# A change to a kernel

A Trainium2 kernel in raw Bass. Each change is traced through the code before it is run; then its result is given, and at the end why.

## The inputs

From the reference program:

~~~python
kernel_name = 'mk_conv_seq_d2_conv_nhwc512_r4_d6e3ec'
~~~

The reference program's inputs, by name, type and shape:

~~~text
x: float32 [8, 32, 32, 128]
L0_conv_ln_scale: float32 [128]
L0_conv_ln_bias: float32 [128]
L0_conv_w_qkv: float32 [128, 384]
L0_conv_b_qkv: float32 [384]
L0_conv_w_out: float32 [128, 128]
L0_conv_b_out: float32 [128]
L1_conv_Win: float32 [128, 128]
L1_conv_b_in: float32 [128]
L1_conv_Wq: float32 [128, 128]
L1_conv_Wk: float32 [128, 128]
L1_conv_Wv: float32 [128, 128]
L1_conv_g1: float32 [128]
L1_conv_be1: float32 [128]
L1_conv_g2: float32 [128]
L1_conv_be2: float32 [128]
L1_conv_Wf1: float32 [128, 256]
L1_conv_bf1: float32 [256]
L1_conv_Wf2: float32 [256, 128]
L1_conv_bf2: float32 [128]
L1_conv_Wout: float32 [128, 128]
L1_conv_bout: float32 [128]
~~~

## The kernel

This version passes the check below. Parts that the changes do not touch are left out, as marked.

~~~python
# ... lines 1 to 5 stand in the diff
T = SIDE * SIDE
TILES = T // P
HALF = 512
HEADS, HD = 8, 16
PAIRS = HEADS // 2
PARTS = 3
ROWS1 = PARTS * 2 * HD
MROW = PARTS * HD
STEPS = PAIRS * TILES
POOL = 4
GRID = SIDE // POOL
POS = GRID * GRID
TOPK = 16
FF = 2 * C
SCALE = HD ** -0.5
SAFE_SQUARES = 60 / SCALE * 2 / 1.02
# ... lines 22 to 61 stand in the diff
    fp32, f32r, bf16, i32 = mybir.dt.float32, mybir.dt.float32r, mybir.dt.bfloat16, mybir.dt.int32
    ALU = mybir.AluOpType
    ACT = mybir.ActivationFunctionType
    AX = mybir.AxisListType
# ... lines 66 to 69 left out
    with ExitStack() as ctx:
        def sb(name, shape, dt=fp32):
            return ctx.enter_context(nc.sbuf_tensor(name, shape, dt))
        def sem(name):
            return ctx.enter_context(nc.semaphore(name))
        wqkv_s, wo_s, win_s = sb("wqkv_s", [P, 3 * C]), sb("wo_s", [P, C]), sb("win_s", [P, C])
        wq1_s, wkv1_s, wf1_s = sb("wq1_s", [P, C]), sb("wkv1_s", [P, 2 * C]), sb("wf1_s", [P, FF])
        wk3 = sb("wk3", [P, PAIRS, PARTS, 2 * HD])
        wf2_s, wout_s = sb("wf2_s", [P, 2, C]), sb("wout_s", [P, C])
        cols = sb("cols", [P, 12])
        LNS, LNB, BQ, BK, G1, BE1, G2, BE2, BO, BF2 = (cols[:, i:i + 1] for i in (0, 1, 2, 3, 4, 5, 6, 7, 10, 11))
# ... lines 81 to 84 left out
        w2o = sb("w2o", [P, 2, C])
# ... lines 86 to 92 left out
        X, xn = sb("X", [P, TILES, C]), sb("xn", [P, TILES, C])
        xhT, xnT = sb("xhT", [P, T]), sb("xnT", [P, T])
        squares, head_mask_b = sb("squares", [P, 2, T], bf16), sb("head_mask_b", [P, 32], bf16)
        peak, prow, flag = sb("peak", [P, 1]), sb("prow", [1, 256]), sb("flag", [1, 1], i32)
        st0, ln0 = sb("st0", [P, TILES, 6]), [sb(f"ln0_{i}", [P, 8, TILES]) for i in range(2)]
        tokx_new, tokx = sb("tokx_new", [P, TILES, C]), sb("tokx", [P, TILES, C])
# ... lines 99 to 107 left out
        tok, tT, q1T = sb("tok", [P, TILES, C]), sb("tT", [P, T]), sb("q1T", [P, T])
        hT, that = sb("hT", [P, 2, T]), sb("that", [P, TILES, C])
        st1, ln1 = sb("st1", [P, TILES, 6]), sb("ln1", [P, 8, TILES])
# ... lines 111 to 123 left out
        E2T = hT[:, 1, :]
        Qt = q1h[:, 0:HALF].rearrange("p (j q) -> p j q", j=PAIRS)
        tok2T, tok2 = Y[:, :, :].rearrange("p t c -> p (t c)"), E2[:, :, :].rearrange("p (t g) k -> p t (g k)", t=TILES)
        k_ones = Y[0:1, :, :].rearrange("o t c -> o (t c)")
        S = ctx.enter_context(nc.psum_tensor("S", [P, 2, T], fp32))
        O = ctx.enter_context(nc.psum_tensor("O", [P, HALF], fp32))
        A = ctx.enter_context(nc.psum_tensor("A", [P, HALF], fp32))
        BC = [ctx.enter_context(nc.psum_tensor(f"BC{i}", [P, HALF], fp32)) for i in range(2)]
# ... lines 132 to 143 left out
        b_filled = [sem("b_filled"), sem("c_filled")]
        b_drained = [sem("b_drained"), sem("c_drained")]
        ln0_ready, xn_ready, that_ready = sem("ln0_ready"), sem("xn_ready"), sem("that_ready")
        before_done = sem("before_done")
        att_done = sem("att_done")
        after_done = sem("after_done")
# ... lines 150 to 153 left out
        stack_in = [sem(f"stack_in{j}") for j in range(PAIRS)]
# ... lines 155 to 173 left out
        def b_after(n, k):
            return b_turn_of[n, k] + 1
# ... lines 176 to 181 left out
        def wait_for_flag(eng, n):
            if n == 0:
                eng.wait_ge(first_dve, FIRST_FLAG)
            else:
                eng.wait_ge(a_drained, a_after(n, "flag", 0))
        block = ctx.enter_context(nc.Block())
        @block.sync
        def _(sp):
            def load_x(n):
                if n > 0:
                    sp.wait_ge(xn_ready, n)
                sp.dma_start(X[:, :, :], x_v[n]).then_inc(x_in, 16)
            def stack(n, j):
                if n > 0:
                    sp.wait_ge(scores_ready, 2 * STEPS * (n - 1) + 2 * TILES * (j + 1))
# ... lines 197 to 223 left out
            def stack1(n):
                for part, q in enumerate((q1h, q1h, q1l)):
                    if part == 0:
                        for h in range(2):
                            sp.wait_ge(b_drained[h], b_after(n, K_Q1 + h))
# ... lines 229 to 234 left out
            def attn_out(n, j):
                if j == 0 and n > 0:
                    for h in range(2):
                        sp.wait_ge(b_drained[h], b_after(n - 1, K_TOK + h))
                sp.wait_ge(on_ready, PAIRS * n + j + 1)
# ... lines 240 to 243 left out
            def store(n):
                for h in range(2):
                    sp.wait_ge(b_drained[h], b_after(n, K_OUT + h))
# ... lines 247 to 249 left out
            for group, loads in (
# ... lines 251 to 255 left out
                for dst, src in loads:
                    sp.dma_start(dst, src).then_inc(group, 16)
# ... lines 258 to 268 left out
            for dst, src in ((wq1_s[:, :], Wq), (wkv1_s[:, 0:C], Wk), (wkv1_s[:, C:2 * C], Wv), (wf1_s[:, :], Wf1),
# ... lines 270 to 272 left out
                sp.dma_start(dst, src).then_inc(weights_in, 16)
# ... lines 274 to 303 left out
            sp.wait_ge(out_done, 2 * 16 * IMAGES)
        @block.gpsimd
        def _(pool):
# ... lines 307 to 309 left out
            def step(n, ins):
                ins.then_inc(consts, 1)
                pool.wait_ge(consts, n)
# ... lines 313 to 327 left out
            def normalise(n):
                wait(ln0_ready, n + 1)
                if n == 1:
                    wait(first_filled, 2)
                else:
                    wait(a_filled, a_after(n - 1, "xn", 1))
                ln = ln0[n % 2]
                for t in range(TILES):
                    ins = pool.tensor_scalar(xn[:, t, :], X[:, t, :], ln[:, 0, t:t + 1], ln[:, 1, t:t + 1],
                                             ALU.subtract, ALU.mult)
                ins.then_inc(xn_ready, 1)
            def place_v(n, j):
                if n == 0:
                    wait(first_dve, 6)
                else:
                    wait(a_drained, a_after(n, "v", 1))
                    wait(pv_done, STEPS * (n - 1) + TILES * (j + 1))
# ... lines 345 to 347 left out
            def means_share(n):
                wait(fold_added, 3)
                wait(ln0_ready, n + 1)
                if n > 0:
                    wait(tokx_moved, n)
                for t in range(TILES):
                    ins = pool.tensor_scalar(tokx_new[:, t, :], win_sum[:, :], ln0[n % 2][:, 0, t:t + 1], None, ALU.mult)
                ins.then_inc(means_ready, 1)
            def square(n):
                wait(a_drained, a_after(n, "k", 1))
                for i, part in enumerate((qh, kh)):
                    ins = pool.tensor_tensor(squares[:, i, :], part[:, :].bitcast(fp32), part[:, :].bitcast(fp32), ALU.mult)
                ins.then_inc(squares_ready, 1)
            def q1_rest(n):
                for h in range(2):
                    wait(b_drained[h], b_after(n, K_Q1 + h))
# ... lines 364 to 369 left out
            def image(n):
                if n > 0:
                    place_v(n, 3)
                    wait(b_drained[1], b_after(n - 1, K_TOK + 1))
                    wait(a_drained, a_after(n, "tokx", 1))
# ... lines 375 to 386 left out
                if n + 2 < IMAGES:
                    normalise(n + 2)
                if n + 1 < IMAGES:
                    for j in range(3):
                        place_v(n + 1, j)
            for n in range(IMAGES):
                image(n)
            q1_rest(IMAGES - 1)
        @block.tensor
        def _(pe):
            def b_turn(n, k):
                if b_turn_of[n, k] > 0:
                    pe.wait_ge(b_drained[k % 2], b_turn_of[n, k])
                return BC[k % 2], b_filled[k % 2]
            def b_ready(n, k):
                pe.wait_ge(b_drained[k % 2], b_after(n, k))
            def a_turn(n, use, i):
                if a_turn_of[n, use, i] > 0:
                    pe.wait_ge(a_drained, a_turn_of[n, use, i])
            def sums_of_squares(bank, filled):
                for i in range(2):
                    for h in range(2):
                        r = 32 * (2 * i + h)
                        mm = pe.matmul(bank[r:r + 32, :], head_mask_b[:, :], squares[:, i, h * HALF:(h + 1) * HALF],
# ... lines 411 to 418 stand in the diff
                        mm = pe.transpose(A[:, t * P:(t + 1) * P], xn[:, 4 * h + t, :], ident[:, :])
                    mm.then_inc(a_filled, 1)
                if s in AT_Q + AT_K:
                    c, h = (0, AT_Q.index(s)) if s in AT_Q else (C, AT_K.index(s))
                    a_turn(n, "k" if c else "q", h)
                    pe.matmul(A[:, :], wqkv_s[:, c:c + C], half(xnT, h), start=True, stop=True).then_inc(a_filled, 1)
                if s in AT_V:
                    a_turn(n, "v", AT_V.index(s))
                    by_token(A, a_filled, [(xnT, wqkv_s[:, 2 * C:3 * C])], AT_V.index(s))
                if s in AT_TOKX:
                    a_turn(n, "tokx", AT_TOKX.index(s))
                    by_token(A, a_filled, [(xhT, win_s[:, :])], AT_TOKX.index(s))
                if s == AT_BOUND:
                    pe.wait_ge(squares_ready, n)
                    a_turn(n, "bound", 0)
                    sums_of_squares(A, a_filled)
                if s == AT_FLAG:
                    a_turn(n, "flag", 0)
                    pe.transpose(A[0:1, 0:P], peak[:, :], ident[:, :]).then_inc(a_filled, 1)
            def row_maxima(n):
                for j in range(PAIRS):
                    pe.wait_ge(stack_in[j], 32 + 16 * STACK_DMAS * (n + 1))
                if n > 0:
                    pe.wait_ge(probs_ready, 2 * STEPS * n)
                pe.sem_inc(pe_passed, 1)
                with pe.Fori(0, TILES) as t:
                    pe.wait_ge(tile_copied, TILES * n + t + 1)
                    for h in range(HEADS):
                        pe.wait_ge(max_drained, MAX_TILES * n + HEADS * t + h + 1)
                        r = 64 * (h % 2)
                        for c in range(2):
                            mm = pe.matmul(S[:, h % 2, c * HALF:(c + 1) * HALF], Qt[r:r + MROW, h // 2, :],
                                           Ks[r:r + MROW, h // 2, c * HALF:(c + 1) * HALF], start=True, stop=True)
                        mm.then_inc(max_filled, 1)
# ... lines 453 to 457 left out
            def scores(n, s, c):
# ... lines 459 to 464 left out
                for a in range(2):
                    head = slice(64 * a, 64 * a + MROW + 1)
                    mm = pe.matmul(S[:, c, a * HALF:(a + 1) * HALF], Ks[head, j, kb * P:(kb + 1) * P],
                                   Qs[head, j, c * HALF:(c + 1) * HALF], start=True, stop=True)
                mm.then_inc(scores_ready, 1)
            def weighted(n, s):
                j, kb = s // TILES, s % TILES
                pe.wait_ge(probs_ready, 2 * STEPS * n + 2 * s + 2)
                if kb == 0:
                    pe.wait_ge(va_ready, PAIRS * n + j + 1)
                    if n > 0 or j > 0:
                        pe.wait_ge(o_turned, PAIRS * n + j)
                for a in range(2):
                    for c in range(2):
                        r = 32 * (2 * a + c)
                        mm = pe.matmul(O[r:r + 32, :], Va[:, kb, 2 * j + a, :], Pr[:, (STEPS * n + s) % 3, c, a * HALF:(a + 1) * HALF],
                                       start=(kb == 0), stop=(kb == TILES - 1))
                mm.then_inc(pv_done, 1)
            def turn4(bank, filled, src, h):
                for t in range(4):
                    mm = pe.transpose(bank[:, t * P:(t + 1) * P], src[:, 4 * h + t, :], ident[:, :])
                mm.then_inc(filled, 1)
            def by_token(bank, filled, pairs, h):
                for t in range(4):
                    c = (4 * h + t) * P
                    for i, (lhs, w) in enumerate(pairs):
                        mm = pe.matmul(bank[:, t * P:(t + 1) * P], lhs[:, c:c + P], w, start=(i == 0),
# ... lines 492 to 512 stand in the diff
                        mm = pe.matmul(bank[0:ROWS1, j * POS:(j + 1) * POS], wk3[:, j, :, :].rearrange("p a b -> p (a b)"),
                                       pooled[:, :], start=True, stop=True)
                    mm.then_inc(filled, 1)
# ... lines 516 to 522 stand in the diff
                        pe.wait_ge(q1_stacked, 16 * STACK1_DMAS * (n + 1))
                    for h in range(2):
# ... lines 525 to 588 stand in the diff
            pe.wait_ge(consts, 2)
            for _ in range(WAKE):
                pe.matmul(FIRST[4][:, 0:P], ident[:, :], ident[:, :], start=True, stop=True)
            for h in range(2):
                pe.wait_ge(xn_ready if h else half_xn, 1)
                turn4(FIRST[6 + h], first_filled, xn, h)
# ... lines 595 to 601 left out
            pe.transpose(BC[0][:, 0:P], wo_s[:, :], ident[:, :])
            pe.transpose(BC[0][:, P:2 * P], wf2_s[:, 0, :], ident[:, :])
            pe.transpose(BC[0][:, 2 * P:3 * P], wf2_s[:, 1, :], ident[:, :]).then_inc(folded, 1)
# ... lines 605 to 607 left out
            pe.matmul(BC[1][:, 0:C], wT[:, 0, :], win_s[:, :], start=True, stop=True)
            pe.matmul(BC[1][:, C:2 * C], wT[:, 1, :], wout_s[:, :], start=True, stop=True)
            pe.matmul(BC[1][:, 2 * C:3 * C], wT[:, 2, :], wout_s[:, :], start=True, stop=True).then_inc(folded, 1)
            pe.matmul(BC[0][:, 0:C], vecB[:, 0, :], win_s[:, :], start=True, stop=True)
            pe.matmul(BC[0][:, C:2 * C], vecB[:, 1, :], wout_s[:, :], start=True, stop=True)
            pe.wait_ge(vsetup, 1)
            pe.matmul(BC[0][:, 2 * C:3 * C], all_ones[:, :], win_s[:, :], start=True, stop=True).then_inc(folded, 1)
# ... lines 615 to 623 left out
            def image(n):
                wait_for_flag(pe, n)
                pe.sem_inc(pe_passed, 1)
                with pe.If(pe.value_load(flag[0:1, 0:1], min_val=0, max_val=HEADS) > 0):
# ... lines 628 to 631 left out
                for s in range(STEPS):
# ... lines 633 to 637 left out
                    if n > 0:
                        before_tasks(n, STEPS + s)
                    if n + 1 < IMAGES:
                        before_tasks(n + 1, s)
                    if n > 1:
                        after_tasks(n - 2, STEPS + s)
                    if n > 0:
                        after_tasks(n - 1, s)
                weighted(n, STEPS - 2)
                weighted(n, STEPS - 1)
            image(0)
            pe.wait_ge(weights_in, 16 * WEIGHT_DMAS)
# ... lines 650 to 661 stand in the diff
            def drain_b(n, k):
                act.wait_ge(b_filled[k % 2], b_after(n, k))
                return BC[k % 2], b_drained[k % 2]
            def exps(n, s, c):
                g = STEPS * n + s
                act.wait_ge(scores_ready, 2 * g + c + 1)
                if c == 0 and g > 2:
# ... lines 669 to 705 stand in the diff
                        act.activation(hT[:, f, :], hT[:, f, :], ACT.Gelu).then_inc(gelu_ready, 1)
            act.wait_ge(fold_in, 16 * FOLD_DMAS)
# ... lines 708 to 720 left out
            act.activation(wT[:, :, :].rearrange("p a c -> p (a c)"), BC[0][:, 0:3 * P], ACT.Copy).then_inc(fold_copied, 1)
            for i, part in enumerate((qh, kh)):
                if i == 1:
                    act.wait_ge(folded, 2)
                    act.activation(wow[:, :], BC[1][:, 0:C], ACT.Copy)
                    act.activation(w2o[:, :, :].rearrange("p a c -> p (a c)"), BC[1][:, C:3 * C], ACT.Copy).then_inc(fold_copied, 1)
# ... lines 727 to 729 left out
            def image(n):
                for s in range(STEPS):
                    exps(n, s, 0)
                    exps(n, s, 1)
                    if n + 1 < IMAGES:
                        before_tasks(n + 1, s)
                    if n > 1:
                        after_tasks(n - 2, STEPS + s)
                    if n > 0:
                        after_tasks(n - 1, s)
            image(0)
# ... lines 741 to 748 stand in the diff
            def step(own, ins):
                ins.then_inc(own[0], 1)
                own[2] += 1
                dve.wait_ge(own[0], own[1] + own[2])
            def drain_a(n, use, i):
                dve.wait_ge(a_filled, a_after(n, use, i))
# ... lines 755 to 764 stand in the diff
                dve.tensor_tensor(v, v_e, v_o, ALU.add)
                step(own, dve.tensor_tensor(d, m_e, m_o, ALU.subtract))
                dve.tensor_scalar(mean, mean, 0.5, None, ALU.mult)
                dve.tensor_scalar(v, v, 1.0 / C, eps, ALU.mult, ALU.add)
                step(own, dve.scalar_tensor_tensor(out=w, in0=d, scalar=0.25, in1=d, op0=ALU.mult, op1=ALU.mult))
                step(own, dve.tensor_tensor(v, v, w, ALU.add))
                dve.tensor_scalar(w, v, -0.5, None, ALU.mult)
                step(own, dve.tensor_scalar(y.bitcast(i32), v.bitcast(i32), -0.5, RSQRT_MAGIC, ALU.mult, ALU.add))
                for k in range(3):
                    step(own, dve.tensor_tensor(g, y, y, ALU.mult))
                    step(own, dve.tensor_tensor(d, g, w, ALU.mult))
                    ins = dve.scalar_tensor_tensor(out=y, in0=d, scalar=1.5, in1=y, op0=ALU.add, op1=ALU.mult)
                    if k < 2:
                        step(own, ins)
                if deviation:
                    step(own, ins)
                    ins = dve.tensor_tensor(ln[:, 6, :], v, y, ALU.mult)
                ins.then_inc(ready, 1)
            def drain_tokx(bank, ln, h):
                for i in range(4):
                    t = 4 * h + i
                    ins = dve.scalar_tensor_tensor(out=tokx_new[:, t, :], in0=bank[:, i * C:(i + 1) * C],
                                                   scalar=ln[:, 6, t:t + 1], in1=tokx_new[:, t, :], op0=ALU.mult, op1=ALU.add)
                return ins
# ... lines 789 to 796 left out
            def bound(own, row):
# ... lines 798 to 803 left out
                return dve.tensor_scalar(flag[:, :], prow[:, 224:225], SAFE_SQUARES, None, ALU.is_gt)
            def before_tasks(n, s):
                if s in AT_Q + AT_K:
                    h = AT_Q.index(s) if s in AT_Q else AT_K.index(s)
                    if s == AT_Q[0]:
                        for j in range(PAIRS):
                            dve.wait_ge(stack_in[j], 32 + 16 * STACK_DMAS * n)
                    drain_a(n, "k" if s in AT_K else "q", h)
                    drain_qk(own_before, A[:, :], s in AT_K, h).then_inc(a_drained, 1)
                if s in AT_V:
                    dve.wait_ge(va_ready, PAIRS * n)
                    drain_a(n, "v", AT_V.index(s))
                    drain_v(A, AT_V.index(s)).then_inc(a_drained, 1)
                if s in AT_TOKX:
                    h = AT_TOKX.index(s)
                    dve.wait_ge(means_ready, n + 1)
                    drain_a(n, "tokx", h)
                    drain_tokx(A, ln0[n % 2], h).then_inc(a_drained, 1)
                if s == AT_BOUND:
                    drain_a(n, "bound", 0)
                    dve.tensor_reduce(peak[:, :], A[:, :], AX.X, ALU.max).then_inc(a_drained, 1)
                if s == AT_FLAG:
                    dve.wait_ge(mrow_in, 16 * HEADS * n)
                    drain_a(n, "flag", 0)
# ... lines 828 to 834 stand in the diff
                dve.sem_inc(dve_passed, 1)
                with dve.Fori(0, TILES) as t:
                    dve.wait_ge(max_filled, MAX_TILES * n + HEADS * t + 1)
                    for a in range(2):
                        head = slice(64 * a, 64 * a + MROW)
                        ins = dve.tensor_copy(Qt[head, :, :], Qs[head, :, bass.ds(t * P, P)].bitcast(fp32))
                    ins.then_inc(tile_copied, 1)
                    for h in range(HEADS):
                        dve.wait_ge(max_filled, MAX_TILES * n + HEADS * t + h + 2)
                        dve.tensor_reduce(mx[:, bass.ds(h * TILES + t, 1)], S[:, h % 2, :], AX.X, ALU.max)\
# ... lines 845 to 847 left out
            def divide_o(n, j):
                own = own_attention
                if n > 0 or j > 0:
                    dve.wait_ge(on_ready, PAIRS * n + j)
                dve.wait_ge(pv_done, STEPS * n + TILES * (j + 1))
                dve.transpose(OT[:, :, :].rearrange("p q e -> p (q e)"), O[:, :]).then_inc(o_turned, 1)
                dve.wait_ge(o_turned, PAIRS * n + j + 1)
                step(own, dve.reciprocal(rden[:, :].unsqueeze(2), OT[:, :, HD:HD + 1]))
                step(own, dve.tensor_tensor(OT[:, :, 0:HD], OT[:, :, 0:HD], rden[:, :].unsqueeze(2).to_broadcast([P, 16, HD]),
                                            ALU.mult))
# ... lines 858 to 866 stand in the diff
                                            ALU.subtract, ALU.mult)
# ... lines 868 to 882 stand in the diff
                        step(own, dve.tensor_reduce(fields.rearrange("p (y x) -> p y x", x=GRID),
# ... lines 884 to 890 stand in the diff
                        for a in range(2):
                            ins = dve.tensor_scalar(K1s[rows1, :, a, :], part[rows1, :, :].bitcast(fp32),
                                                    pair_mask[rows1, a:a + 1], None, ALU.mult)
                        return ins
# ... lines 895 to 897 left out
                    step(own, place(slice(0, ROWS1), k1h))
                    place(low, k1l).then_inc(drained, 1)
# ... lines 900 to 906 stand in the diff
                        bank, drained = drain_b(n, k)
                        ins = dve.tensor_reduce(r8[:, 2 * j + h:2 * j + h + 1], bank[:, :], AX.X, ALU.max)
                        if k < K_RT - 1:
                            ins.then_inc(drained, 1)
# ... lines 911 to 921 stand in the diff
                    step(own, dve.tensor_tensor(rsel[:, :], rB[:, :], ident[0:POS, 0:POS], ALU.mult))
                    step(own, dve.tensor_reduce(rcol[:, :], rsel[:, :], AX.X, ALU.add))
                    dve.tensor_scalar(rgt[:, :], rB[:, :], rcol[:, 0:1], None, ALU.is_gt)
                    step(own, dve.scalar_tensor_tensor(out=rsel[:, :], in0=rB[:, :], scalar=rcol[:, 0:1], in1=below[:, :],
                                                      op0=ALU.is_equal, op1=ALU.mult))
                    step(own, dve.tensor_tensor(rgt[:, :], rgt[:, :], rsel[:, :], ALU.add))
# ... lines 928 to 934 stand in the diff
                                      mask.to_broadcast([P, HEADS, TOPK]), ALU.mult).then_inc(drained, 1)
                    bank, drained = drain_b(n, K_SELV)
# ... lines 937 to 943 stand in the diff
                        step(own, dve.tensor_reduce(m2[:, G * h:G * h + G], sc, AX.X, ALU.max))
# ... lines 945 to 951 stand in the diff
                        step(own, dve.tensor_reduce(den2[:, g], E2[:, g, :], AX.X, ALU.add))
# ... lines 953 to 972 stand in the diff
            dve.memset(all_ones[:, :], 1.0)
            dve.memset(ones_row[:, :], 1.0)
# ... lines 975 to 981 left out
            dve.tensor_copy(iota_f[:, :], iota_i[:, :]).then_inc(vsetup, 1)
# ... lines 983 to 989 stand in the diff
                if t == 3:
                    ins.then_inc(half_xn, 1)
            ins.then_inc(xn_ready, 1)
# ... lines 993 to 1004 left out
            dve.tensor_tensor(tok_bias[:, :], BC[0][:, 0:C], rows[:, 1, :], ALU.add).then_inc(fold_added, 1)
            dve.tensor_tensor(out_bias[:, :], BC[0][:, C:2 * C], rows[:, 2, :], ALU.add).then_inc(fold_added, 1)
            dve.tensor_copy(win_sum[:, :], BC[0][:, 2 * C:3 * C]).then_inc(fold_added, 1)
            dve.wait_ge(first_filled, 9)
            dve.tensor_reduce(peak[:, :], FIRST[4], AX.X, ALU.max).then_inc(first_dve, 1)
            dve.wait_ge(first_filled, 10)
            bound(own, FIRST[5][0:1, 0:P]).then_inc(first_dve, 1)
            assert own[2] == FIRST_STEPS
            dve.wait_ge(means_ready, 1)
            for h in range(2):
                dve.wait_ge(first_filled, 11 + h)
                drain_tokx(BC[h], ln0[0], h).then_inc(first_dve, 1)
            def image(n):
                wait_for_flag(dve, n)
                dve.sem_inc(dve_passed, 1)
                with dve.If(dve.value_load(flag[0:1, 0:1], min_val=0, max_val=HEADS) > 0):
# ... lines 1021 to 1025 left out
                for s in range(STEPS):
                    if s > 0 and s % TILES == 0:
                        divide_o(n, s // TILES - 1)
                    if n > 0:
                        before_tasks(n, STEPS + s)
                    if n + 1 < IMAGES:
                        before_tasks(n + 1, s)
                    if n > 1:
                        after_tasks(n - 2, STEPS + s)
                    if n > 0:
                        after_tasks(n - 1, s)
                    if n == 0 and s == 0:
                        first_norm(1)
                    if s == AT_LN0 and n + 2 < IMAGES:
                        first_norm(n + 2)
                divide_o(n, PAIRS - 1)
            image(0)
# ... lines 1043 to 1050 stand in the diff
        'L1_conv_g2', 'L1_conv_be2', 'L1_conv_Wf1', 'L1_conv_bf1', 'L1_conv_Wf2', 'L1_conv_bf2', 'L1_conv_Wout',
        'L1_conv_bout']
_OUTS = [((8, 32, 32, 128), 'float32')]
def kernel(**inputs):
    import numpy as _np
    import concourse.bacc as _bacc
    from concourse import mybir as _mybir
    from concourse.bass_utils import run_bass_kernel_spmd as _run
# ... lines 1059 to 1064 left out
    for i, (shape, dtype) in enumerate(_OUTS):
# ... lines 1066 to 1071 left out
~~~

## The check

Each version is built for the chip and then run in the instruction-level simulator with its race detector on. The run must end, and the outputs must be finite and agree with the reference within bounds. A version can fail by a data race, a semaphore race, a deadlock, NaN or inf, wrong values, a read of memory that it has not written, or a refusal by the build. The simulator fills memory that was never written with NaN and refuses most reads of bytes that still belong to an earlier tile.

## Change 1, to the kernel above

~~~diff
--- before.py
+++ after.py
@@ -1,5 +1,6 @@
 import concourse.bass as bass
 from concourse import mybir
+from collections import namedtuple
 from contextlib import ExitStack
 P = 128
 IMAGES, SIDE, C = 8, 32, 128
@@ -22,40 +23,48 @@
 LN0_EPS, LN1_EPS = 1e-6, 1e-3
 RSQRT_MAGIC = float(0x5F3759DF)
 AT_LN0 = 22
-AT_XN, AT_Q, AT_K, AT_V, AT_TOKX = (10, 12), (15, 17), (19, 21), (23, 31), (32, 33)
+AT_XN, AT_XN_SECOND = (2, 5), (6, 8)
+AT_Q, AT_K, AT_V, AT_TOKX = (15, 17), (19, 21), (23, 25), (29, 33)
 AT_BOUND, AT_FLAG = 26, 28
-AT_TOK, AT_T, AT_Q1, AT_PK, AT_SC, AT_RT, AT_RB = 3, 8, 9, 12, (15, 16, 17, 18), 19, 20
-AT_SEL, AT_S2, AT_E2, AT_PT, AT_TOK2, AT_TT2, AT_T2 = 22, 25, 25, 27, 29, 30, 34
-AT_FF, AT_GELU, AT_OUT = (37, 39), 41, (43, 45)
-AFTER_END = 46
-WARM = {AT_TOK: 4, AT_T: 28, AT_PK: 8, AT_SC[0]: 36, AT_SEL: 8, AT_PT: 16, AT_T2: 22, AT_OUT[0]: 8}
+After = namedtuple("After", "tok norm1 t q1 pk sc rt rb sel s2 exp2 e2 pt tok2 norm2 tt2 t2 ff gelu wout out")
+USUAL = After(tok=3, norm1=8, t=12, q1=13, pk=15, sc=(18, 19, 20, 21), rt=22, rb=23, sel=25, s2=27, exp2=28, e2=28, pt=30,
+              tok2=31, norm2=34, tt2=33, t2=37, ff=(39, 39), gelu=39, wout=40, out=(41, 43))
+ENDING = After(tok=3, norm1=8, t=12, q1=13, pk=14, sc=(17, 18, 19, 20), rt=21, rb=22, sel=23, s2=24, exp2=25, e2=25, pt=27,
+               tok2=28, norm2=30, tt2=29, t2=32, ff=(33, 33), gelu=33, wout=34, out=(35, 36))
+AFTER_END = 44
+def plan(n):
+    return ENDING if n >= IMAGES - 2 else USUAL
+def xn_steps(n):
+    return AT_XN_SECOND if n == 1 else AT_XN
+WARM = {ENDING.tok: 4, ENDING.t: 28, ENDING.pk: 8, ENDING.sc[0]: 36, ENDING.sel: 8, ENDING.pt: 16, ENDING.t2: 22, ENDING.out[0]: 8}
 WAKE = 24
 K_TOK, K_T, K_Q1, K_PK, K_PV, K_SC, K_RT, K_RB, K_SELK, K_SELV = 0, 2, 4, 6, 7, 8, 16, 17, 18, 19
 K_S2, K_PT, K_TOK2, K_TT2, K_T2, K_FF, K_OUT = 20, 22, 24, 26, 28, 30, 34
 FIRST_STEPS = 18
-A_USES = {**{AT_XN[h]: ("xn", h) for h in range(2)}, **{AT_Q[h]: ("q", h) for h in range(2)},
-          **{AT_K[h]: ("k", h) for h in range(2)}, **{AT_V[h]: ("v", h) for h in range(2)},
-          **{AT_TOKX[h]: ("tokx", h) for h in range(2)}, AT_BOUND: ("bound", 0), AT_FLAG: ("flag", 0)}
-B_USES = {AT_TOK: (K_TOK, 2), AT_T: (K_T, 2), AT_Q1: (K_Q1, 2), AT_PK: (K_PK, 2),
-          **{AT_SC[j]: (K_SC + 2 * j, 2) for j in range(PAIRS)}, AT_RT: (K_RT, 1), AT_RB: (K_RB, 1),
-          AT_SEL: (K_SELK, 2), AT_S2: (K_S2, 2), AT_PT: (K_PT, 2), AT_TOK2: (K_TOK2, 2), AT_TT2: (K_TT2, 2),
-          AT_T2: (K_T2, 2), **{AT_FF[f]: (K_FF + 2 * f, 2) for f in range(2)}, **{AT_OUT[h]: (K_OUT + h, 1) for h in range(2)}}
 def a_turns():
     turns = {}
     for g in range(STEPS * (IMAGES + 1)):
         for n in range(1, IMAGES):
-            use = A_USES.get(g - STEPS * (n - 1))
-            if use is not None:
-                turns[n, use[0], use[1]] = len(turns)
+            for use, steps in (("xn", xn_steps(n)), ("q", AT_Q), ("k", AT_K), ("v", AT_V), ("tokx", AT_TOKX),
+                               ("bound", (AT_BOUND,)), ("flag", (AT_FLAG,))):
+                for i, s in enumerate(steps):
+                    if s == g - STEPS * (n - 1):
+                        turns[n, use, i] = len(turns)
     return turns
+def b_uses(at):
+    return ((at.tok, K_TOK, 2), (at.t, K_T, 2), (at.q1, K_Q1, 2), (at.pk, K_PK, 2),
+            *((at.sc[j], K_SC + 2 * j, 2) for j in range(PAIRS)), (at.rt, K_RT, 1), (at.rb, K_RB, 1), (at.sel, K_SELK, 2),
+            (at.s2, K_S2, 2), (at.pt, K_PT, 2), (at.tok2, K_TOK2, 2), (at.tt2, K_TT2, 2), (at.t2, K_T2, 2),
+            *((at.ff[f], K_FF + 2 * f, 2) for f in range(2)), (at.wout, K_OUT, 2))
 def b_turns():
     turns, used = {}, [0, 0]
     for g in range(STEPS * (IMAGES + 3)):
         for n in range(IMAGES):
-            k0, count = B_USES.get(g - STEPS * (n + 1), (0, 0))
-            for k in range(k0, k0 + count):
-                turns[n, k] = used[k % 2]
-                used[k % 2] += 1
+            for s, k0, count in b_uses(plan(n)):
+                if s == g - STEPS * (n + (2 if n == IMAGES - 1 else 1)):
+                    for k in range(k0, k0 + count):
+                        turns[n, k] = used[k % 2]
+                        used[k % 2] += 1
     return turns
 def two_layers(nc, x, ln_scale, ln_bias, w_qkv, b_qkv, w_out, b_out, Win, b_in, Wq, Wk, Wv, g1, be1, g2, be2,
                Wf1, bf1, Wf2, bf2, Wout, bout, out):
@@ -411,8 +420,8 @@
                                        start=True, stop=True)
                 mm.then_inc(filled, 1)
             def before_tasks(n, s):
-                if s in AT_XN:
-                    h = AT_XN.index(s)
+                if s in xn_steps(n):
+                    h = xn_steps(n).index(s)
                     pe.wait_ge(xn_ready, n + 1)
                     a_turn(n, "xn", h)
                     for t in range(4):
@@ -492,21 +501,22 @@
                                        stop=(i == len(pairs) - 1))
                 mm.then_inc(filled, 1)
             def after_tasks(n, s):
-                if s == AT_TOK:
+                at = plan(n)
+                if s == at.tok:
                     for side in range(2):
                         pe.wait_ge(attn_in[side], 16 * ATTN_DMAS * (PAIRS // 2) * (n + 1))
                     for h in range(2):
                         by_token(*b_turn(n, K_TOK + h), [(attnT, wow[:, :])], h)
-                if s == AT_T:
+                if s == at.t:
                     for h in range(2):
                         pe.wait_ge(that_ready, 4 * n + 1 + h)
                         turn4(*b_turn(n, K_T + h), that, h)
-                if s == AT_Q1:
+                if s == at.q1:
                     for h in range(2):
                         b_ready(n, K_T + h)
                         bank, filled = b_turn(n, K_Q1 + h)
                         pe.matmul(bank[:, :], wq1_s[:, :], half(tT, h), start=True, stop=True).then_inc(filled, 1)
-                if s == AT_PK:
+                if s == at.pk:
                     pe.wait_ge(pooled_ready, 2 * n + 2)
                     bank, filled = b_turn(n, K_PK)
                     for j in range(PAIRS):
@@ -516,7 +526,7 @@
                     bank, filled = b_turn(n, K_PV)
                     pe.matmul(bank[0:POS, 0:2 * C], pooled[:, :], wkv1_s[:, :], start=True, stop=True).then_inc(filled, 1)
                 for j in range(PAIRS):
-                    if s != AT_SC[j]:
+                    if s != at.sc[j]:
                         continue
                     if j == 0:
                         b_ready(n, K_PK)
@@ -525,64 +535,67 @@
                         bank, filled = b_turn(n, K_SC + 2 * j + h)
                         pe.matmul(bank[:, :], K1s[:, j, :, :].rearrange("p a b -> p (a b)"), half(Q1s[0:ROWS1, j, :], h),
                                   start=True, stop=True).then_inc(filled, 1)
-                if s == AT_RT:
+                if s == at.rt:
                     b_ready(n, K_RT - 1)
                     bank, filled = b_turn(n, K_RT)
                     pe.sem_inc(pe_passed, 1)
                     pe.transpose(bank[0:1, 0:P], r1[:, :], ident[:, :]).then_inc(filled, 1)
-                if s == AT_RB:
+                if s == at.rb:
                     b_ready(n, K_RT)
                     bank, filled = b_turn(n, K_RB)
                     pe.matmul(bank[0:POS, 0:POS], ones_row[:, :], red[:, :], start=True, stop=True).then_inc(filled, 1)
-                if s == AT_SEL:
+                if s == at.sel:
                     pe.wait_ge(hot_ready, n + 1)
                     bank, filled = b_turn(n, K_SELK)
                     pe.matmul(bank[:, 0:TOPK], pkv[:, 0:C], hot[:, 0, :], start=True, stop=True).then_inc(filled, 1)
                     bank, filled = b_turn(n, K_SELV)
                     pe.matmul(bank[:, 0:C], hot[:, :, :].rearrange("p a b -> p (a b)"), pkv[:, C:2 * C],
                               start=True, stop=True).then_inc(filled, 1)
-                if s == AT_S2:
+                if s == at.s2:
                     b_ready(n, K_Q1)
                     b_ready(n, K_Q1 + 1)
                     b_ready(n, K_SELK)
                     for h in range(2):
                         by_token(*b_turn(n, K_S2 + h), [(q1T, bd_k[:, :, :].rearrange("p a b -> p (a b)"))], h)
-                if s == AT_PT:
+                if s == at.pt:
                     for h in range(2):
                         pe.wait_ge(e2_ready, 2 * n + 1 + h)
                         turn4(*b_turn(n, K_PT + h), E2[:, :, :].rearrange("p (t h) k -> p t (h k)", t=TILES), h)
-                if s == AT_TOK2:
+                if s == at.tok2:
                     for h in range(2):
                         b_ready(n, K_PT + h)
                         by_token(*b_turn(n, K_TOK2 + h), [(E2T, bd_v[:, :, :].rearrange("p a b -> p (a b)"))], h)
-                if s == AT_TT2:
+                if s == at.tt2:
                     for h in range(2):
                         b_ready(n, K_TOK2 + h)
                         turn4(*b_turn(n, K_TT2 + h), tok2, h)
-                if s == AT_T2:
+                if s == at.t2:
                     for h in range(2):
                         pe.wait_ge(that_ready, 4 * n + 3 + h)
                         turn4(*b_turn(n, K_T2 + h), that, h)
-                if s in AT_FF:
-                    f = AT_FF.index(s)
+                for f in range(2):
+                    if s != at.ff[f]:
+                        continue
                     for h in range(2):
                         b_ready(n, K_T2 + h)
                         bank, filled = b_turn(n, K_FF + 2 * f + h)
                         pe.matmul(bank[:, :], wf1_s[:, f * C:(f + 1) * C], half(tT, h), start=True, stop=True)\
                             .then_inc(filled, 1)
-                if s in AT_OUT:
-                    h = AT_OUT.index(s)
-                    bank, filled = b_turn(n, K_OUT + h)
-                    for t in range(4):
-                        c = (4 * h + t) * P
-                        pe.matmul(bank[:, t * P:(t + 1) * P], tok2T[:, c:c + P], wout_s[:, :], start=(t == 0), stop=False)
+                if s == at.wout:
+                    for h in range(2):
+                        bank, filled = b_turn(n, K_OUT + h)
+                        for t in range(4):
+                            c = (4 * h + t) * P
+                            pe.matmul(bank[:, t * P:(t + 1) * P], tok2T[:, c:c + P], wout_s[:, :], start=(t == 0), stop=False)
+                if s in at.out:
+                    h = at.out.index(s)
                     for f in range(2):
                         pe.wait_ge(gelu_ready, 2 * n + 1 + f)
                         for t in range(4):
                             c = (4 * h + t) * P
-                            mm = pe.matmul(bank[:, t * P:(t + 1) * P], hT[:, f, c:c + P], w2o[:, f, :],
+                            mm = pe.matmul(BC[h][:, t * P:(t + 1) * P], hT[:, f, c:c + P], w2o[:, f, :],
                                            start=False, stop=(t == 3 and f == 1))
-                    mm.then_inc(filled, 1)
+                    mm.then_inc(b_filled[h], 1)
             def by_token_first(bank, lhs, w, h):
                 by_token(bank, first_filled, [(lhs, w)], h)
             pe.sem_inc(max_filled, 1)
@@ -650,12 +663,13 @@
             pe.wait_ge(first_dve, FIRST_DVE)
             for n in range(1, IMAGES):
                 image(n)
+            for s in range(STEPS, AFTER_END):
+                after_tasks(IMAGES - 2, s)
             for s in range(AFTER_END):
                 for _ in range(WARM.get(s, 0)):
                     for a in range(2):
                         head = slice(64 * a, 64 * a + MROW + 1)
                         pe.matmul(S[:, 0, a * HALF:(a + 1) * HALF], Ks[head, 0, 0:P], Qs[head, 0, 0:HALF], start=True, stop=True)
-                after_tasks(IMAGES - 2, STEPS + s)
                 after_tasks(IMAGES - 1, s)
         @block.scalar
         def _(act):
@@ -669,37 +683,38 @@
                     act.wait_ge(pv_done, g - 2)
                 act.activation(Pr[:, g % 3, c, :], S[:, c, :], ACT.Exp, scale=SCALE).then_inc(probs_ready, 1)
             def before_tasks(n, s):
-                if s in AT_XN:
-                    h = AT_XN.index(s)
+                if s in xn_steps(n):
+                    h = xn_steps(n).index(s)
                     act.wait_ge(a_filled, a_after(n, "xn", h))
                     act.activation(half(xhT, h), A[:, :], ACT.Copy)
                     act.activation(half(xnT, h), A[:, :], ACT.Identity, bias=LNB, scale=LNS).then_inc(a_drained, 1)
             def after_tasks(n, s):
-                if s in (AT_T, AT_T2):
-                    g, be, k0 = (G1, BE1, K_T) if s == AT_T else (G2, BE2, K_T2)
+                at = plan(n)
+                if s in (at.t, at.t2):
+                    g, be, k0 = (G1, BE1, K_T) if s == at.t else (G2, BE2, K_T2)
                     for h in range(2):
                         bank, drained = drain_b(n, k0 + h)
                         act.activation(half(tT, h), bank[:, :], ACT.Identity, bias=be, scale=g).then_inc(drained, 1)
-                if s == AT_Q1:
+                if s == at.q1:
                     if n > 0:
                         act.wait_ge(q1_stacked, 16 * STACK1_DMAS * n)
                     for h in range(2):
                         bank, drained = drain_b(n, K_Q1 + h)
                         act.activation(half(q1T, h), bank[:, :], ACT.Copy)
                         act.activation(half(q1h, h), bank[:, :], ACT.Copy).then_inc(drained, 1)
-                if s in (AT_PT, AT_TT2):
-                    dst, k0 = {AT_PT: (E2T, K_PT), AT_TT2: (tok2T, K_TT2)}[s]
-                    if s == AT_TT2 and n > 0:
+                if s in (at.pt, at.tt2):
+                    dst, k0 = {at.pt: (E2T, K_PT), at.tt2: (tok2T, K_TT2)}[s]
+                    if s == at.tt2 and n > 0:
                         act.wait_ge(out_done, 2 * 16 * n)
                     for h in range(2):
                         bank, drained = drain_b(n, k0 + h)
                         act.activation(half(dst, h), bank[:, :], ACT.Copy).then_inc(drained, 1)
-                if s == AT_S2:
+                if s == at.exp2:
                     for h in range(2):
                         act.wait_ge(b_drained[h], b_after(n, K_S2 + h))
                         g = slice(TILES * HEADS // 2 * h, TILES * HEADS // 2 * (h + 1))
                         act.activation(E2[:, g, :], E2[:, g, :], ACT.Exp, scale=SCALE).then_inc(e2_exp, 1)
-                if s == AT_GELU:
+                if s == at.gelu:
                     for f in range(2):
                         for h in range(2):
                             act.wait_ge(b_drained[h], b_after(n, K_FF + 2 * f + h))
@@ -741,8 +756,9 @@
             act.wait_ge(weights_in, 16 * WEIGHT_DMAS)
             for n in range(1, IMAGES):
                 image(n)
+            for s in range(STEPS, AFTER_END):
+                after_tasks(IMAGES - 2, s)
             for s in range(AFTER_END):
-                after_tasks(IMAGES - 2, STEPS + s)
                 after_tasks(IMAGES - 1, s)
         @block.vector
         def _(dve):
@@ -755,10 +771,11 @@
             def drain_b(n, k):
                 dve.wait_ge(b_filled[k % 2], b_after(n, k))
                 return BC[k % 2], b_drained[k % 2]
-            def layer_norm(own, src, st, ln, eps, ready, deviation=False):
+            def statistics(src, st):
                 for t in range(TILES):
                     ins = dve.bn_stats(st[:, t, :], src[:, t, :])
-                step(own, ins)
+                return ins
+            def layer_norm(own, st, ln, eps, ready, deviation=False):
                 m_e, v_e, m_o, v_o = (st[:, :, i] for i in (1, 2, 4, 5))
                 mean, y, d, v, w, g = (ln[:, i, :] for i in range(6))
                 dve.tensor_tensor(mean, m_e, m_o, ALU.add)
@@ -828,7 +845,8 @@
                     bound(own_before, A[0:1, 0:P]).then_inc(a_drained, 1)
             def first_norm(n):
                 dve.wait_ge(x_in, 16 * (n + 1))
-                layer_norm(own_before, X, st0, ln0[n % 2], LN0_EPS, ln0_ready, deviation=True)
+                step(own_before, statistics(X, st0))
+                layer_norm(own_before, st0, ln0[n % 2], LN0_EPS, ln0_ready, deviation=True)
             def row_maxima(n):
                 for j in range(PAIRS):
                     dve.wait_ge(stack_in[j], 32 + 16 * STACK_DMAS * (n + 1))
@@ -858,9 +876,10 @@
                 if n > 0 or j >= 2:
                     dve.wait_ge(attn_in[j % 2], 16 * ATTN_DMAS * (PAIRS // 2 * n + j // 2))
                 dve.transpose(On[:, j % 2, :], OT[:, :, :].rearrange("p q e -> p (q e)")).then_inc(on_ready, 1)
-            def normal_form(own, src):
-                layer_norm(own, src, st1, ln1, LN1_EPS, after_done)
-                own[2] += 1
+            def normal_form(own, src, n, k):
+                if n >= 0:
+                    for h in range(2):
+                        dve.wait_ge(b_filled[h], b_after(n, k + h))
                 dve.wait_ge(own[0], own[1] + own[2])
                 for t in range(TILES):
                     ins = dve.tensor_scalar(that[:, t, :], src[:, t, :], ln1[:, 0, t:t + 1], ln1[:, 1, t:t + 1],
@@ -868,15 +887,20 @@
                     if t % 4 == 3:
                         ins.then_inc(that_ready, 1)
             def after_tasks(n, s):
+                at = plan(n)
                 own = own_after
-                if s == AT_TOK:
+                if s == at.tok:
                     dve.wait_ge(tokx_moved, n + 1)
                     for h in range(2):
                         bank, drained = drain_b(n, K_TOK + h)
                         dve.tensor_tensor(flat4(tok, h), bank[:, :], flat4(tokx, h), ALU.add).then_inc(drained, 1)
                         dve.wait_ge(drained, b_after(n, K_TOK + h))
-                    normal_form(own, tok)
-                if s == AT_T:
+                    step(own, statistics(tok, st1))
+                    layer_norm(own, st1, ln1, LN1_EPS, after_done)
+                    own[2] += 1
+                if s == at.norm1:
+                    normal_form(own, tok, n - 1, K_T2)
+                if s == at.t:
                     for h in range(2):
                         dve.wait_ge(b_drained[h], b_after(n, K_T + h))
                         fields = pooled[:, POS // 2 * h:POS // 2 * (h + 1)]
@@ -884,7 +908,7 @@
                                                     half(tT, h).rearrange("p (y a x b) -> p y x a b", y=GRID // 2, a=POOL, x=GRID),
                                                     AX.XY, ALU.add))
                         dve.tensor_scalar(fields, fields, 1.0 / POOL ** 2, None, ALU.mult).then_inc(pooled_ready, 1)
-                if s == AT_PK:
+                if s == at.pk:
                     bank, drained = drain_b(n, K_PK)
                     keys = bank[0:ROWS1, 0:PAIRS * POS].rearrange("p (j k) -> p j k", j=PAIRS)
                     def place(rows1, part):
@@ -900,7 +924,7 @@
                     bank, drained = drain_b(n, K_PV)
                     dve.tensor_copy(pkv[:, :], bank[0:POS, 0:2 * C]).then_inc(drained, 1)
                 for j in range(PAIRS):
-                    if s != AT_SC[j]:
+                    if s != at.sc[j]:
                         continue
                     for h in range(2):
                         k = K_SC + 2 * j + h
@@ -911,11 +935,11 @@
                     if j == PAIRS - 1:
                         step(own, ins)
                         dve.tensor_reduce(r1[:, :], r8[:, :], AX.X, ALU.max).then_inc(b_drained[1], 1)
-                if s == AT_RT:
+                if s == at.rt:
                     bank, drained = drain_b(n, K_RT)
                     step(own, dve.tensor_copy(rrow[:, :], bank[0:1, 0:P]))
                     dve.tensor_tensor(red[:, :], rrow[:, 0:POS], rrow[:, POS:2 * POS], ALU.max).then_inc(drained, 1)
-                if s == AT_RB:
+                if s == at.rb:
                     bank, drained = drain_b(n, K_RB)
                     dve.tensor_copy(rB[:, :], bank[0:POS, 0:POS]).then_inc(drained, 1)
                     dve.wait_ge(drained, b_after(n, K_RB))
@@ -928,7 +952,7 @@
                     step(own, dve.tensor_reduce(rank[:, :], rgt[:, :], AX.X, ALU.add))
                     dve.tensor_scalar(hot[:, :, :], iota_f[:, :].unsqueeze(1).to_broadcast([POS, HEADS, TOPK]),
                                       rank[:, 0:1], None, ALU.is_equal).then_inc(hot_ready, 1)
-                if s == AT_SEL:
+                if s == at.sel:
                     mask = head_mask[:, :].unsqueeze(2)
                     bank, drained = drain_b(n, K_SELK)
                     dve.tensor_tensor(bd_k[:, :, :], bank[:, 0:TOPK].unsqueeze(1).to_broadcast([P, HEADS, TOPK]),
@@ -937,7 +961,7 @@
                     dve.tensor_tensor(bd_v[:, :, :], bank[:, 0:C].rearrange("p (h d) -> p h d", h=HEADS),
                                       mask.to_broadcast([P, HEADS, HD]), ALU.mult).then_inc(drained, 1)
                 G = TILES * HEADS // 2
-                if s == AT_S2:
+                if s == at.s2:
                     for h in range(2):
                         bank, drained = drain_b(n, K_S2 + h)
                         sc = bank[:, :].rearrange("p (g k) -> p g k", k=TOPK)
@@ -945,7 +969,7 @@
                         dve.tensor_tensor(E2[:, G * h:G * h + G, :], sc,
                                           m2[:, G * h:G * h + G].unsqueeze(2).to_broadcast([P, G, TOPK]),
                                           ALU.subtract).then_inc(drained, 1)
-                if s == AT_E2:
+                if s == at.e2:
                     for h in range(2):
                         g = slice(G * h, G * h + G)
                         dve.wait_ge(e2_exp, 2 * n + 1 + h)
@@ -953,20 +977,26 @@
                         step(own, dve.reciprocal(m2[:, g], den2[:, g]))
                         dve.tensor_tensor(E2[:, g, :], E2[:, g, :], m2[:, g].unsqueeze(2).to_broadcast([P, G, TOPK]),
                                           ALU.mult).then_inc(e2_ready, 1)
-                if s == AT_TOK2:
+                if s == at.tok2:
                     for h in range(2):
                         bank, drained = drain_b(n, K_TOK2 + h)
                         dve.tensor_tensor(flat4(tok2, h), bank[:, :], flat4(tok, h), ALU.add).then_inc(drained, 1)
                         dve.wait_ge(drained, b_after(n, K_TOK2 + h))
-                    normal_form(own, tok2)
-                if s in AT_FF:
-                    f = AT_FF.index(s)
+                    step(own, statistics(tok2, st1))
+                if s == at.norm2 - 2:
+                    layer_norm(own, st1, ln1, LN1_EPS, after_done)
+                    own[2] += 1
+                if s == at.norm2:
+                    normal_form(own, tok2, n, K_T)
+                for f in range(2):
+                    if s != at.ff[f]:
+                        continue
                     for h in range(2):
                         bank, drained = drain_b(n, K_FF + 2 * f + h)
                         dve.tensor_scalar(hT[:, f, h * HALF:(h + 1) * HALF], bank[:, :], cols[:, 8 + f:9 + f], None, ALU.add)\
                             .then_inc(drained, 1)
-                if s in AT_OUT:
-                    h = AT_OUT.index(s)
+                if s in at.out:
+                    h = at.out.index(s)
                     bank, drained = drain_b(n, K_OUT + h)
                     dve.tensor_tensor(tiles4(Y, h), bank[:, :].rearrange("p (t c) -> p t c", t=4),
                                       out_bias[:, :].unsqueeze(1).to_broadcast([P, 4, C]), ALU.add).then_inc(drained, 1)
@@ -983,7 +1013,8 @@
             own_before, own_after, own_attention = [before_done, 0, 0], [after_done, 0, 0], [att_done, 0, 0]
             own = [first_steps, 0, 0]
             dve.wait_ge(x_in, 16)
-            layer_norm(own, X, st0, ln0[0], LN0_EPS, ln0_ready, deviation=True)
+            step(own, statistics(X, st0))
+            layer_norm(own, st0, ln0[0], LN0_EPS, ln0_ready, deviation=True)
             dve.wait_ge(ln0_ready, 1)
             for t in range(TILES):
                 ins = dve.tensor_scalar(xn[:, t, :], X[:, t, :], ln0[0][:, 0, t:t + 1], ln0[0][:, 1, t:t + 1], ALU.subtract, ALU.mult)
@@ -1043,8 +1074,9 @@
             dve.wait_ge(weights_in, 16 * WEIGHT_DMAS)
             for n in range(1, IMAGES):
                 image(n)
+            for s in range(STEPS, AFTER_END):
+                after_tasks(IMAGES - 2, s)
             for s in range(AFTER_END):
-                after_tasks(IMAGES - 2, STEPS + s)
                 after_tasks(IMAGES - 1, s)
 _INS = ['x', 'L0_conv_ln_scale', 'L0_conv_ln_bias', 'L0_conv_w_qkv', 'L0_conv_b_qkv', 'L0_conv_w_out', 'L0_conv_b_out',
         'L1_conv_Win', 'L1_conv_b_in', 'L1_conv_Wq', 'L1_conv_Wk', 'L1_conv_Wv', 'L1_conv_g1', 'L1_conv_be1',
~~~

### Trace

1. The diff, in order.
 - Import of `namedtuple`.
 - Constants: `AT_XN` 10,12 → 2,5 (6,8 for n=1); `AT_V` 23,31 → 23,25; `AT_TOKX` 32,33 → 29,33. The after schedule becomes `USUAL`/`ENDING`, and `AFTER_END` is 44.
 - `a_turns`, `b_turns`: rebuilt numbering of bank A and of BC0/BC1.
 - PE: `xn_steps`, `at.*`; the projection matmuls move to `wout` for both halves; `out` writes `BC[h]` and increments `b_filled[h]`.
 - Tails of PE, ACT and DVE: image 6 finishes before image 7 starts.
 - ACT: `exp2`, `gelu`, `t2`, `tt2` steps.
 - DVE: `statistics` is split from `layer_norm`; `normal_form` is deferred to `norm1`/`norm2`; buffers `st1`, `ln1`, `that`; semaphores `after_done`, `b_filled`.
 - DVE prologue: `statistics` followed by `layer_norm`.

2. Bank A numbering. STEPS is 4*8 = 32. In image m each engine calls `before_tasks(m, 32+s)` and then `before_tasks(m+1, s)`; both sit at g = 32m+s, and `a_turns` visits n ascending. n=1: xn 6,8, q 15,17, k 19,21, v 23,25, bound 26, flag 28, tokx 29 give turns 0..10, and tokx h=1 at g=33 is turn 11. Image 2's xn is at g=34 and 37, turns 12 and 13. For n=7, tokx h=1 falls at g=225, inside the range. The numbering matches issue order.

3. Does the earlier xn overwrite `xhT` or `xnT` still in use? ACT writes them after `act.wait_ge(a_filled, a_after(n, "xn", h))`. For n=2 that is a fill at image 1 step 2. PE issued image 1's last tokx matmul at step 1 and its v matmuls at step 25 of image 0. The Trainium skill says matmuls complete in program order, so that fill implies the reads are over. Closed.

4. Turn 0, xn of image 1, has no `a_drained` wait and moves from step 10 to step 6. Is A still being read from the prologue? PE enters image 0 through `wait_for_flag(pe, 0)`, on `first_dve` reaching FIRST_FLAG. The FIRST bank map and that constant are left out. The entry wait precedes step 6 as it preceded step 10, and the printed DVE work after bound reads BC[h] for tokx. No new access before that wait is printed.

5. Can xn starve at step 2? PE waits `xn_ready >= n+1`. Image n+2 is normalised in the pool's `image(n)`, after `ln0_ready` n+3, which comes from `first_norm(n+2)` at DVE step 22, and after the fill of xn(n+1), at step 5 or 8. It is consumed at step 2 of image n+1. The printed pool tasks ahead of it wait at most on k at step 21 and Q1 at step 13. Image 1 needs `first_norm(1)` after step 0 and `first_filled` 2, both before step 6. The placement of `normalise(1)` is left out, but its printed waits are met early.

6. Earlier v and tokx. v h=1 waits `va_ready >= 4n`, exactly the same count as v h=0 already had at step 23; `place_v(n-1, 3)` leads the pool's image n-1. tokx h=0 at step 29 waits `means_ready` n+1; `means_share` needs `ln0_ready` and `tokx_moved`, and the printed end of the pool's image holds only `normalise` and `place_v`, so it sits ahead of those. Its possible neighbours, `q1_rest` (13) and `square` (21), come before 29. No cycle. The `tokx_new` write follows the means by that same wait.

7. BC numbering. For n ≤ 6 the task sits at g = 32(n+1)+s, and for n=7 at 288+s. Image 5 (USUAL) ends at 192+43 = 235, image 6 steps 11; image 6 ends at 224+36 = 260; image 7 runs 291..324, below 352. The new tails run `range(32, 44)` for image 6 and then `range(44)` for image 7, and image(7) already ran image 6's 0..31. All three engines use the same loops. Usual overlap, in steps of the next image: tt2 1, tok 3, t2 5, ff 7, wout 8, out 9 and 11, t 12, q1 13. The numbering follows issue order, including n before n+1.

8. Is anything put in BC0/BC1 between wout and out? wout is 8, outs are 9 and 11, next t is 12. For ENDING it is 34, 35, 36, with nothing else live. `start=(t == 0)` clears the bank's bits once; t=1..3 overwrite clear columns; the later `start=False` matmuls add where the bits are set. WARM writes S, other work writes A, S and O. K_OUT=34 is even, so bank h is `BC[h]` and the count on `b_filled[h]` is still one per half. Sums are intact.

9. `tok2T` is Y. wout h waits through `b_turn` for every earlier drain of bank h, TT2+h included, so its half is written. DVE's out h=0 writes Y only after K_OUT's fill, issued after both wout halves, so PE's reads have finished. `out` waits `gelu_ready` for both f before using hT. Closed.

10. Deferred norms. tok at step 3: stats stepped, `layer_norm` ends with an unwaited `after_done` increment and `own[2] += 1`. Does another own step intervene before norm1 at 8? The other image's steps 35..40 hold t2, ff and wout; DVE's ff drains use `b_drained`, not own. Second norm, USUAL: stats 31, `layer_norm` at 32, wait at 34 (next image's step 2), then tok at 3; nothing steps own at 0..2 otherwise. ENDING: tok2 and norm2-2 are both 28, and the stats block stands first in the code; norm2 is 30. The wait counts agree. `st1` and `ln1` are read at 0 and 2 before being rewritten at 3, behind `dve.wait_ge(drained, b_after(n, K_TOK + h))`. The new read of `ln1` follows `dve.wait_ge(own[0], own[1] + own[2])`.

11. `that` reuse. norm1 of n waits `b_filled[h]` for T2 of n-1, at PE step 5, and T2 needed norm2 at step 2: earlier than 8. norm2 waits T of n. `that_ready`: two increments per norm, order norm2(n-1) at 2 then norm1(n) at 8, so 4n+1+h and 4n+3+h hold. `tok` is not rewritten before 8, and tok2 (E2) lives until the next S2 drain at 27.

12. tT: ff(n) reads at 7, t(n+1) writes at 12 after a later PE fill. E2T = hT[:,1]: out reads by 11, pt writes at 30. exp2 and e2 share step 28 (25): ACT waits the S2 drains of 27 (24), DVE waits `e2_exp`. gelu shares 39 (33) with ff, and PE does not wait on gelu until out. No cycle.

13. SP's loop order is left out. Later events are T and Q1 (9 → 13). stack1 must finish by sc at 18 (17), and in the step loop the DVE waits on `stack_in` and `attn_in` that SP feeds stand at 15 (`stack_in`), 16 and 24 (`attn_in`), all after 13. store is needed by tt2 at 33 (29). In the tail, either order of `stack1(7)` and `store(6)` works: Q1(7) waits for no store, and K_OUT(6) is drained before Q1(7).

14. Weighing: no fault appears. The riskiest new access is the deferred `that` write at norm1 over the previous image's transposes, closed by `dve.wait_ge(b_filled[h], b_after(n, k + h))`; next is the split output group, closed by the turn numbering in step 8. Remaining doubt lies in the unseen SP and pool order. The forecast is a pass.

Verdict before the run: it passes the check (chance of passing: 86 in 100).

### Result

The version passed the check. It also gave the right result on a Trainium2 chip.

## Why change 1 passed

A near version failed with a data race:

~~~text
RaceCondition: Single-core race (core 0)
WRITE(that) without proper synchronization with prior op READ(that) which is PE instruction #2720, but this WRITE is only synchronized with PE instructions through #2703.
Prior Instruction I-6423 :  PE Matmult wait:S[b_drained]>=105 out=[dt.float32@BC0_set:[[512, 128], [1, 128]]] in=[dt.float32@ident_set:[[128, 128], [1, 128]], dt.float32@that_set:[[1024, 128], [1, 128]]] start_tensor_calc=True stop_tensor_calc=True is_transpose=True tile_size=(128, 128) tile_position=(0, 0) 
[cut]
~~~

From that version to this one (the hunks that bear on the fault; 6 others are left out):

~~~diff
--- before.py
+++ after.py
@@ -30,6 +30,6 @@
 USUAL = After(tok=3, norm1=8, t=12, q1=13, pk=15, sc=(18, 19, 20, 21), rt=22, rb=23, sel=25, s2=27, exp2=28, e2=28, pt=30,
               tok2=31, norm2=34, tt2=33, t2=37, ff=(39, 39), gelu=39, wout=40, out=(41, 43))
-ENDING = After(tok=3, norm1=5, t=9, q1=10, pk=12, sc=(15, 16, 17, 18), rt=19, rb=20, sel=21, s2=22, exp2=23, e2=24, pt=25,
-               tok2=26, norm2=27, tt2=27, t2=30, ff=(31, 31), gelu=31, wout=32, out=(33, 34))
+ENDING = After(tok=3, norm1=8, t=12, q1=13, pk=14, sc=(17, 18, 19, 20), rt=21, rb=22, sel=23, s2=24, exp2=25, e2=25, pt=27,
+               tok2=28, norm2=30, tt2=29, t2=32, ff=(33, 33), gelu=33, wout=34, out=(35, 36))
 AFTER_END = 44
 def plan(n):
@@ -875,5 +877,8 @@
                     dve.wait_ge(attn_in[j % 2], 16 * ATTN_DMAS * (PAIRS // 2 * n + j // 2))
                 dve.transpose(On[:, j % 2, :], OT[:, :, :].rearrange("p q e -> p (q e)")).then_inc(on_ready, 1)
-            def normal_form(own, src):
+            def normal_form(own, src, n, k):
+                if n >= 0:
+                    for h in range(2):
+                        dve.wait_ge(b_filled[h], b_after(n, k + h))
                 dve.wait_ge(own[0], own[1] + own[2])
                 for t in range(TILES):
@@ -895,5 +900,5 @@
                     own[2] += 1
                 if s == at.norm1:
-                    normal_form(own, tok)
+                    normal_form(own, tok, n - 1, K_T2)
                 if s == at.t:
                     for h in range(2):
~~~

The fragile place is `that`, which holds both norms' outputs. The old schedule had T2 at 34 (step 2 of the next image) and `tok` at 3. DVE's wait for the TOK fill, placed before `normal_form`, therefore showed that the T2 transposes had ended. T2 at 37 (step 5) falls after TOK, so that cover is gone.

The near version had `norm1=5` in ENDING. Image 6's norm1 then met image 5's T2 in one step, with only `own[0]` waited on. The message fits. Each image uses BC0 18 times, so images 0 to 4 give 90. Image 5's uses before K_T2 give 14, and image 6's TOK gives 1. The total is 105, the printed `b_drained` wait, so the read is T2 of image 5, h=0. The write is likely image 6's norm1, since the message does not name its step.

Here `dve.wait_ge(b_filled[h], b_after(n, k + h))` waits on both T2 fills. ENDING also moves norm1 to 8, after DVE's FF drains at step 7, whose fills PE issues after T2. By the code either protection covers this pair, but each alone was not run.

The rule comes from the message: a write must be synchronised with the PE read before it. The skill page adds that matmuls complete in program order, so a later fill proves an earlier read.

The trace in hindsight. Step 11 decided it, naming the T2 wait before norm1. Step 13 is partly false: it puts the `attn_in` waits "at 15 (`stack_in`), 16 and 24 (`attn_in`), all after 13". With n > 0, `divide_o(n, 0)` also waits on `attn_in[0]` at step 8, and j=3 waits after the loop. The step 8 count is 2n DMA groups, already required by PE's `tok` at step 3, so no cycle follows. Step 2 is also partly false: it says that in image m "each engine calls `before_tasks(m, 32+s)`", but ACT's `image` calls only `before_tasks(n + 1, s)`. ACT's `before_tasks` holds only the `xn` steps, all below 32, so the numbering still matches.

Step 11 left out that the FF drains at step 7 also cover norm1 at 8. Steps 4, 5, 6 and 13 leaned on left-out constants or on unseen Pool and SP order; the pass shows that these orders neither deadlock nor race in the simulator, and one chip run gave the right result.

To carry over. When a step table is re-timed and a norm is split from the drain that preceded it, recheck for each rewrite of a shared buffer which `b_filled` wait proves the last PE read. Do this also where two step plans meet, such as USUAL image 5 and ENDING image 6.
